# A change to a kernel

A Trainium2 kernel in raw Bass. Each change is traced through the code before it is run; then its result is given, and at the end why.

## The inputs

From the reference program:

~~~python
kernel_name = 'mk_early_fusion_embed_d2_tok_img1024_r4_a4c287'
~~~

The reference program's inputs, by name, type and shape:

~~~text
x: float32 [32, 3, 96, 96]
x_txt: int32 [32, 77]
L0_tok_W: float32 [768, 256]
L0_tok_b: float32 [256]
L0_tok_cls_token: float32 [1, 1, 256]
L0_txt_emb: float32 [8000, 256]
L0_txt_pos_emb: float32 [512, 256]
L0_txt_ln1_g: float32 [256]
L0_txt_ln1_b: float32 [256]
L0_txt_ln2_g: float32 [256]
L0_txt_ln2_b: float32 [256]
L0_txt_ln3_g: float32 [256]
L0_txt_ln3_b: float32 [256]
L0_txt_Wq: float32 [256, 1024]
L0_txt_bq: float32 [1024]
L0_txt_Wk: float32 [256, 1024]
L0_txt_bk: float32 [1024]
L0_txt_Wv: float32 [256, 1024]
L0_txt_bv: float32 [1024]
L0_txt_Wo: float32 [1024, 256]
L0_txt_bo: float32 [256]
L0_txt_W1: float32 [256, 1024]
L0_txt_b1: float32 [1024]
L0_txt_W2: float32 [1024, 256]
L0_txt_b2: float32 [256]
L0_attn_W_qkv: float32 [2048, 256]
L0_attn_conv_w: float32 [2048, 1, 4]
L0_attn_W_z: float32 [1024, 256]
L0_attn_W_b: float32 [16, 256]
L0_attn_W_a: float32 [16, 256]
L0_attn_dt_bias: float32 [16]
L0_attn_A_log: float32 [16]
L0_attn_norm_weight: float32 [64]
L0_attn_W_out: float32 [256, 1024]
L0_ffn_gate_w: float32 [32, 256]
L0_ffn_w_gate_up: float32 [32, 256, 256]
L0_ffn_w_down: float32 [32, 128, 256]
L0_ffn_shared_w_gate_up: float32 [256, 256]
L0_ffn_shared_w_down: float32 [128, 256]
L1_attn_W_in: float32 [256, 1024]
L1_attn_conv_w: float32 [512, 1, 4]
L1_attn_conv_b: float32 [512]
L1_attn_W_xproj: float32 [512, 33]
L1_attn_A_log: float32 [512, 16]
L1_attn_D: float32 [512]
L1_attn_W_out: float32 [512, 256]
L1_ffn_proj: float32 [256, 16]
L1_ffn_C1: float32 [16, 128]
L1_ffn_Win1: float32 [257, 128]
L1_ffn_Wout1: float32 [1024, 128]
L1_ffn_C2: float32 [16, 128]
L1_ffn_Win2: float32 [1025, 128]
L1_ffn_Wout2: float32 [256, 128]
~~~

## The kernel

This version passes the check below. Parts that the changes do not touch are left out, as marked.

~~~python
from contextlib import ExitStack
import concourse.bass as bass
from concourse import mybir
F32 = mybir.dt.float32
I32 = mybir.dt.int32
U32 = mybir.dt.uint32
ALU = mybir.AluOpType
ACT = mybir.ActivationFunctionType
AX_X = mybir.AxisListType.X
B = 32
D = 256
KD = D // 128
NI = 36
NT = 77
S = 1 + NI + NT
# ... lines 16 to 21 left out
NE, TOPK, CAP = 32, 4, 256
SLOTS = NE * CAP
# ... lines 24 to 27 left out
GS = 4
class Chain:
# ... lines 30 to 35 left out
    def note(self, ins):
        self.n += 1
        ins.then_inc(self.sem, 1)
    def sync(self):
        self.eng.wait_ge(self.sem, self.n)
    def end(self):
        if self.n:
            self.eng.wait_ge(self.sem, self.n)
            self.eng.sem_clear(self.sem)
        self.n = 0
def bcast(ap, n):
    return ap.unsqueeze(2).to_broadcast([ap.shape[0], ap.shape[1], n])
class Core:
# ... lines 49 to 54 left out
    def gpsimd_dma_sem(self, name):
        return self.ctx.enter_context(self.nc.semaphore(name))
# ... lines 57 to 68 left out
    def keep(self, name, shape, dt=F32):
        return self.ctx.enter_context(self.nc.sbuf_tensor(name, shape, dt))
def constants(c, rows_x, hid):
    nc, dr = c.nc, c.dram
    c.zero_row = c.keep("zero_row", [128, D])
    c.zeros_out = c.ctx.enter_context(nc.semaphore("zeros_out"))
    c.ident = c.keep("ident", [128, 128])
    c.upto = c.keep("upto", [S, S])
    c.after = c.keep("after", [S, S])
    c.before = c.keep("before", [S, S])
# ... lines 79 to 158 left out
def text_attention(c, x1d, aT):
# ... lines 160 to 166 left out
    with ExitStack() as ctx:
        def sb(name, shape, dt=F32):
            return ctx.enter_context(nc.sbuf_tensor(name, shape, dt))
        w_qk, w_v = sb("w_qk", [128, KD, 2 * H * DH]), sb("w_v", [128, KD, H * DH])
        b_qk, b_v = sb("b_qk", [128, 16]), sb("b_v", [128, 8])
        pos, g1, b1 = (sb(n, [NT, D]) for n in ("pos", "ln1_g", "ln1_b"))
# ... lines 173 to 176 left out
        stats, mv, rstd = sb("stats", [NT, 6]), sb("mv", [NT, 2]), sb("rstd", [NT, 1])
        xT = [sb(f"xT{k}", [128, KD, P2]) for k in range(3)]
# ... lines 179 to 181 left out
        ps = ctx.enter_context(nc.psum_tensor("t_ps", [128, 8, 512], F32))
# ... lines 183 to 189 left out
        emb_in = [c.gpsimd_dma_sem(f"emb_in{k}") for k in range(2)]
        TW = 9
        with nc.Block() as block:
# ... lines 193 to 217 left out
            def _(pool):
                def gather(i):
                    if i >= 2:
                        pool.wait_ge(x0_ready, i - 1)
                    pool.indirect_dma_start(out=emb[i % 2][:, :], out_offset=None, in_=dr["L0_txt_emb"],
                                            in_offset=bass.IndirectOffsetOnAxis(ap=rows[:, i:i + 1], axis=0)).then_inc(emb_in[i % 2], 16)
# ... lines 224 to 226 left out
                for i in range(B):
                    pool.wait_ge(var_ready, i + 1)
                    pool.tensor_tensor(rstd[:, :], rstd[:, :], c.minus_half[0:NT, 0:1], ALU.pow).then_inc(rstd_ready, 1)
# ... lines 230 to 232 left out
            def _(dve):
                ch = Chain(dve, t_dve)
                def embed(i):
                    dve.wait_ge(emb_in[i % 2], 16 * (i // 2) + 16)
                    dve.tensor_tensor(x0[i % 2][:, :], emb[i % 2][:, :], pos[:, :], ALU.add).then_inc(x0_ready, 1)
# ... lines 238 to 240 left out
                    dve.tensor_scalar(rstd[:, :], mv[:, 1:2], LN_EPS, None, ALU.add).then_inc(var_ready, 1)
                    ch(dve.scalar_tensor_tensor(xg[i % 2][:, :], x0[i % 2][:, :], mv[:, 0:1], g1[:, :], ALU.subtract, ALU.mult))
                def affine(i):
# ... lines 244 to 247 left out
                    dve.scalar_tensor_tensor(x1[i % 2][:, :], xg[i % 2][:, :], rstd[:, :], b1[:, :], ALU.mult, ALU.add).then_inc(x1_ready, 1)
# ... lines 249 to 267 left out
                def normalise(i):
                    dve.wait_ge(exp_done, i + 1)
                    ch(dve.tensor_reduce(sums[:, :], pr[i % 2][:, :, :], AX_X, ALU.add))
                    ch(dve.reciprocal(inv[:, :], sums[:, :]))
                    dve.tensor_tensor(pr[i % 2][:, :, :], pr[i % 2][:, :, :], bcast(inv[:, :], NT), ALU.mult).then_inc(p_ready, 1)
# ... lines 273 to 307 left out
            def _(act):
                def xT_read(i):
                    act.wait_ge(x1_t, i + 1)
                    if i >= 6 and i % 2 == 0:
                        act.wait_ge(v_mm, 2 * (i - 4))
                    act.copy(xT[i // 2 % 3][:, :, (i % 2) * NT:(i % 2 + 1) * NT],
                             ps[:, 7, 0:KD * NT].rearrange("p (k t) -> p k t", k=KD)).then_inc(xT_ready, 1)
# ... lines 315 to 351 left out
            def _(pe):
                def turn(i):
                    pe.wait_ge(x1_ready, i + 1)
                    if i >= 4:
                        pe.wait_ge(v_ready, 2 * (i - 3) + 1)
                    elif i:
                        pe.wait_ge(xT_ready, i)
                    for k in range(KD):
                        last = pe.transpose(ps[:, 7, k * NT:(k + 1) * NT], x1[i % 2][:, k * 128:(k + 1) * 128], c.ident[0:NT, 0:NT])
                    last.then_inc(x1_t, 1)
# ... lines 362 to 456 left out
def text_mlp(c, x1d, aT, hid):
    nc, dr = c.nc, c.dram
    F = 4 * D
    FT = F // 128
    TP = 112
    U = 2 * TP
    UNITS = B * NT // U
    with ExitStack() as ctx:
        def sb(name, shape, dt=F32):
            return ctx.enter_context(nc.sbuf_tensor(name, shape, dt))
# ... lines 467 to 472 left out
        stats, mv, rstd = sb("m_stats", [TP, 2, 6]), sb("m_mv", [TP, 2, 2]), sb("m_rstd", [TP, 2])
        stats3, mv3, rstd3 = sb("m_stats3", [TP, 2, 6]), sb("m_mv3", [TP, 2, 2]), sb("m_rstd3", [TP, 2])
        xT, hT = sb("m_xT", [128, KD, U]), [sb(f"m_hT{k}", [128, FT, U]) for k in range(2)]
        o = [sb(f"m_o{k}", [TP, 2, D]) for k in range(2)]
        ps = ctx.enter_context(nc.psum_tensor("m_ps", [128, 8, 512], F32))
# ... lines 478 to 498 left out
        with nc.Block() as block:
# ... lines 500 to 529 left out
            def _(pool):
                for m in range(UNITS):
                    pool.wait_ge(var2_ready, m + 1)
                    pool.tensor_tensor(rstd[:, :], rstd[:, :], c.minus_half[0:TP, 0:2], ALU.pow).then_inc(rstd2_ready, 1)
# ... lines 534 to 536 left out
            def _(dve):
# ... lines 538 to 542 left out
                def attended(m):
# ... lines 544 to 549 left out
                    dve.tensor_scalar(rstd[:, :], mv[:, :, 1], LN_EPS, None, ALU.add).then_inc(var2_ready, 1)
# ... lines 551 to 591 left out
            def _(act):
                def xT_read(m):
                    act.wait_ge(x3_t, m + 1)
                    if m:
                        act.wait_ge(h_mm, 4 * m)
                    for k in range(KD):
                        act.activation(xT[:, k, :], ps[:, 2, k * U:(k + 1) * U], ACT.Identity, bias=o3[:, k:k + 1],
                                       scale=g3[:, k:k + 1]).then_inc(xT_ready, 1)
# ... lines 600 to 614 left out
            def _(pe):
# ... lines 616 to 623 left out
                def turn(m):
                    pe.wait_ge(x3_ready, m + 1)
                    if m:
                        pe.wait_ge(xT_ready, 2 * m)
                    for k in range(KD):
                        for u in range(2):
                            last = pe.transpose(ps[:, 2, k * U + u * TP:k * U + (u + 1) * TP], x3[:, u, k * 128:(k + 1) * 128],
                                                c.ident[0:TP, 0:TP])
                    last.then_inc(x3_t, 1)
# ... lines 633 to 659 left out
def prepare(c, hid, xts, gates):
    nc, dr = c.nc, c.dram
    GROUPS = B // GS
    L = GS * S
    with ExitStack() as ctx:
        def sb(name, shape, dt=F32):
            return ctx.enter_context(nc.sbuf_tensor(name, shape, dt))
        w_ab, bias, coef = sb("w_ab", [128, KD, 2 * H]), sb("ab_bias", [S, H]), sb("ab_coef", [S, 2 * H])
        hs = [sb(f"g_h{n}", [S, GS, D]) for n in range(2)]
        stats, mv = sb("g_stats", [S, GS, 6]), [sb(f"g_mv{n}", [S, GS, 2]) for n in range(2)]
        rstd = [sb(f"g_rstd{n}", [S, GS]) for n in range(2)]
        xn, xT = [sb(f"g_xn{n}", [S, GS, D]) for n in range(2)], [sb(f"g_xT{n}", [128, KD, L]) for n in range(2)]
        soft = sb("g_soft", [S, B, 2 * H])
        ps = ctx.enter_context(nc.psum_tensor("g_ps", [128, 6, 512], F32))
# ... lines 674 to 678 left out
        with nc.Block() as block:
            @block.sync
            def _(sp):
# ... lines 682 to 692 left out
                for g in range(GROUPS):
# ... lines 694 to 697 left out
                    sp.dma_start(xts[:, :, g * L:(g + 1) * L], xT[g % 2][:, :, :]).then_inc(xT_out[g % 2], 16)
                for n in range(2):
                    sp.wait_ge(xT_out[n], 16 * (GROUPS // 2))
            @block.gpsimd
            def _(pool):
                for g in range(GROUPS):
                    pool.wait_ge(gvar_ready, g + 1)
                    pool.tensor_tensor(rstd[g % 2][:, :], rstd[g % 2][:, :], c.minus_half[0:S, 0:GS], ALU.pow).then_inc(grstd_ready, 1)
            @block.vector
            def _(dve):
                ch = Chain(dve, g_dve)
                def stat(g):
# ... lines 710 to 716 left out
                    dve.tensor_scalar(rstd[g % 2][:, :], mv[g % 2][:, :, 1], LN_EPS, None, ALU.add).then_inc(gvar_ready, 1)
                def scale(g):
# ... lines 719 to 743 left out
                dve.wait_ge(ab_read, 2 * GROUPS)
# ... lines 745 to 754 left out
            def _(act):
                ch = Chain(act, g_act)
                for g in range(GROUPS):
# ... lines 758 to 761 left out
                    act.copy(xT[g % 2][:, :, :], ps[:, 2 * (g % 2):2 * (g % 2) + 2, 0:L]).then_inc(gxT_ready, 1)
                act.wait_ge(gw_in, 64)
                act.activation(coef[:, 0:H], coef[:, 0:H], ACT.Exp).then_inc(log1p_done, 1)
                act.wait_ge(ab_read, 2 * GROUPS)
# ... lines 766 to 770 left out
            def _(pe):
                pe.wait_ge(gw_in, 64)
                def turn(g):
                    pe.wait_ge(gxn_ready, g + 1)
                    if g >= 2:
                        pe.wait_ge(gxT_ready, g - 1)
                    for k in range(KD):
                        for s in range(GS):
                            last = pe.transpose(ps[:, 2 * (g % 2) + k, s * S:(s + 1) * S], xn[g % 2][:, s, k * 128:(k + 1) * 128],
                                                c.ident[0:S, 0:S])
                        last.then_inc(g_t, 1)
                def gate(g):
# ... lines 783 to 807 left out
def delta_net(c, hid, xts):
    nc, dr = c.nc, c.dram
    CT, TAPS = 16, 4
    BW, NB = 32, 4
    W = 2 * S
# ... lines 813 to 821 left out
    with ExitStack() as ctx:
        def sb(name, shape, dt=F32):
            return ctx.enter_context(nc.sbuf_tensor(name, shape, dt))
# ... lines 825 to 828 left out
        xT, xz = sb("d_xT", [128, KD, W]), sb("d_xz", [128, KD, W])
# ... lines 830 to 842 left out
        ps = ctx.enter_context(nc.psum_tensor("d_ps", [128, 8, 512], F32))
# ... lines 844 to 872 left out
        with nc.Block() as block:
            @block.sync
            def _(sp):
                def load_x(r):
                    need(sp, qkv_mm, r.n * 8)
                    sp.sem_inc(sp_gate, 1)
                    sp.dma_start(xT[:, :, :], xts[:, :, bass.ds(r.n * W, W)]).then_inc(xT_in, 16)
                def store_h(r, s):
                    sp.wait_ge(h_r, r.n * 2 + s + 1)
                    sp.sem_inc(sp_gate, 1)
                    sp.dma_start(hid[bass.ds(r.sample(s), 1)].rearrange("b s d -> (b s) d"), h[s][:, :]).then_inc(h_out[s], 16)
                def blocks_out(p, s):
                    sp.wait_ge(nt_r, p.n * 8 + 4 * s + 4)
                    sp.sem_inc(sp_gate, 1)
# ... lines 887 to 890 left out
                def iteration(p, a=True, proj=True, z=True, d=True):
                    if d:
                        r = p.shift(-2)
                        for s in range(2):
                            need(sp, h_out[s], r.n * 16)
                            sp.sem_inc(sp_gate, 1)
                            sp.dma_start(h[s][:, :], hid[bass.ds(r.sample(s), 1)].rearrange("b s d -> (b s) d")).then_inc(h_in[s], 16)
# ... lines 898 to 901 left out
                    if z:
# ... lines 903 to 908 left out
                        sp.sem_inc(sp_gate, 1)
                        sp.wait_ge(x_clear, r.n * 2 + 2)
                        sp.sem_inc(sp_gate, 1)
# ... lines 912 to 915 left out
                        sp.sem_inc(sp_gate, 1)
# ... lines 917 to 924 left out
                    if a:
                        need(sp, z_mm, p.n * 4)
                        sp.sem_inc(sp_gate, 1)
                        sp.dma_start(xz[:, :, :], xts[:, :, bass.ds(p.n * W, W)]).then_inc(xz_in, 16)
# ... lines 929 to 956 left out
            def _(pool):
# ... lines 958 to 968 left out
                def clear_x(r, s):
                    need(pool, o_mm, r.n * 4 - 2 + 2 * s)
                    pool.sem_inc(pool_gate, 1)
# ... lines 972 to 975 left out
                def mask_blocks(p):
                    pool.wait_ge(ue_in, p.n * 16 + 16)
                    pool.sem_inc(pool_gate, 1)
# ... lines 979 to 981 left out
                    pool.sem_inc(pool_gate, 1)
# ... lines 983 to 1008 left out
            def _(dve):
# ... lines 1010 to 1078 left out
                def silu(r, half):
                    y = yv[r.par] if half else yqk
                    y = y[:, :, :, :].rearrange("p c s t -> p (c s) t")
                    th = raw[:, 8 * half:8 * half + 8, :, TAPS - 1:].rearrange("p c s t -> p (c s) t")
                    dve.wait_ge(th_r, r.n * 2 + half + 1)
                    dve.scalar_tensor_tensor(y, th, 1.0, y, ALU.add, ALU.mult).then_inc(yy_r, 1)
# ... lines 1085 to 1154 left out
            def _(act):
# ... lines 1156 to 1166 left out
                def decay_terms(p, v):
                    s, u = divmod(v, 2)
                    for o in range(2):
                        need(act, dec_mm, p.n * 8 + 2 * v + o - 1)
                        for m in range(4):
                            head = 8 * u + 4 * (m // 2) + 2 * o + m % 2
                            last = act.activation(gl[o][:, m, :], c.upto[:, :], ACT.Copy,
                                                  scale=gates[:, bass.ds(p.sample(s), 1), head:head + 1].rearrange("p a h -> p (a h)"))
# ... lines 1175 to 1197 left out
                def tanh(r, half):
                    y = yv[r.par] if half else yqk
                    act.wait_ge(conv_r, r.n * 48 + 24 * half + 24)
                    act.activation(raw[:, 8 * half:8 * half + 8, :, TAPS - 1:].rearrange("p c s t -> p (c s) t"),
                                   y[:, :, :, :].rearrange("p c s t -> p (c s) t"), ACT.Tanh).then_inc(th_r, 1)
                def gate_tanh(r, n):
                    s = n // 2
                    act.wait_ge(z_mm, r.n * 4 + n + 1)
                    need(act, on_r, r.n * 2 - 1 + s)
                    act.activation(sz[s][:, (n % 2) * 512:(n % 2 + 1) * 512], ps[0:S, n % 2, :], ACT.Tanh).then_inc(thz_r, 1)
                def oT_read(r, s):
                    need(act, wo_mm, r.n * 2 + s)
                    for n in range(2):
                        act.wait_ge(ot_mm, r.n * 4 + 2 * s + n + 1)
                        act.activation(oT[:, 4 * n:4 * n + 4, :], ps[:, 6 + n, 0:4 * S].rearrange("p (k t) -> p k t", k=4),
                                       ACT.Copy, scale=gain[:, :]).then_inc(oT_r, 1)
# ... lines 1214 to 1293 left out
            def _(pe):
                def products(p, v):
                    s, u = divmod(v, 2)
                    if v == 0:
                        pe.wait_ge(yy_r, p.n * 2 + 1)
                        need(pe, xc_r, p.n * 8 - 8)
                    else:
                        pe.wait_ge(nt_r, p.n * 8 + 2 * v)
                        pe.wait_ge(qm_r, p.n * 4 + v)
                    for n in range(2):
                        for o in range(2):
                            k, r = 2 * u + n, DH * o
                            last = pe.matmul(ps[0:S, 2 + o, n * W:(n + 1) * W].rearrange("p (q t) -> p q t", q=2),
                                             yqk[r:r + DH, 4 + k, s, :], yqk[r:r + DH, k:k + 5:4, s, :], start=True, stop=True)
                            if n:
                                last.then_inc(kq_mm, 1)
# ... lines 1310 to 1342 left out
                def output_turn(r, s):
# ... lines 1344 to 1346 left out
                    for t in range(8):
                        last = pe.transpose(ps[:, 6 + t // 4, (t % 4) * S:(t % 4 + 1) * S], on[s][:, t * 128:(t + 1) * 128],
                                            c.ident[0:S, 0:S])
# ... lines 1350 to 1356 left out
                def values(r, a):
                    pe.wait_ge(yy_r, r.n * 2 + 2)
                    for m, (s, g) in enumerate(CHAINS):
# ... lines 1360 to 1365 left out
                        for t in range(4):
                            last = pe.matmul(ps[0:S, VBANK[m], t * 128:(t + 1) * 128], yv[r.par][:, 4 * g + t, s, :], c.ident[:, :],
                                             start=(t == 0), stop=True, is_transpose=True, skip_group_check=True)
                        last.then_inc(vt_mm, 1)
                def join(r, a):
                    for m, (s, g) in enumerate(CHAINS):
# ... lines 1372 to 1378 left out
                        pe.sem_inc(pe_gate, 1)
# ... lines 1380 to 1384 left out
                def inverse(r):
                    for m, (s, g) in enumerate(CHAINS):
# ... lines 1387 to 1389 left out
                        pe.sem_inc(pe_gate, 1)
# ... lines 1391 to 1395 left out
                def solve(r):
                    for q, rows in enumerate(HALVES):
                        if q:
                            for m, (s, g) in enumerate(CHAINS):
                                pe.wait_ge(xc_r, r.n * 8 + m + 1)
                                pe.sem_inc(pe_gate, 1)
# ... lines 1402 to 1405 left out
                        for m, (s, g) in enumerate(CHAINS):
# ... lines 1407 to 1410 left out
                            pe.sem_inc(pe_gate, 1)
# ... lines 1412 to 1422 left out
                def iteration(p, a=True, proj=True, z=True, d=True):
# ... lines 1424 to 1428 left out
                    def unit(v):
                        if a:
                            products(p, v)
# ... lines 1432 to 1451 left out
                        values(r, a)
                        join(r, a)
                        inverse(r)
                        solve(r)
                pe.wait_ge(dw_in, 16 * DW)
                pe.wait_ge(d_init, INIT + 1)
                first_turns(iteration)
                with pe.Fori(0, LOOPS) as j:
                    for k in range(2):
                        iteration(Pair(j, 4 + k))
                last_turns(iteration)
def group_stats(dve, ch, slots, stats, mv, rstd, var_ready):
    for s in range(GS):
        ch.note(dve.bn_stats(stats[:, s, :], slots[:, s, :]))
    ch.sync()
    for s in range(GS):
        ch.note(dve.bn_aggr(mv[:, s, :], stats[:, s, :]))
    ch.sync()
    dve.tensor_scalar(rstd[:, :], mv[:, :, 1], LN_EPS, None, ALU.add).then_inc(var_ready, 1)
def group_scale(dve, ch, slots, mv, rstd, xn, rstd_ready, n):
    dve.wait_ge(rstd_ready, n)
    for s in range(GS):
        last = dve.tensor_scalar(xn[:, s, :], slots[:, s, :], mv[:, s, 0:1], rstd[:, s:s + 1], ALU.subtract, ALU.mult)
        if s < GS - 1:
            ch.note(last)
    ch.sync()
    return last
def group_norm(dve, ch, slots, stats, mv, rstd, xn, var_ready, rstd_ready, n):
    group_stats(dve, ch, slots, stats, mv, rstd, var_ready)
    return group_scale(dve, ch, slots, mv, rstd, xn, rstd_ready, n)
def route(c, slots_all, gates_all, rows_x, hid):
    nc, dr = c.nc, c.dram
    with ExitStack() as ctx:
# ... lines 1485 to 1492 stand in the diff
        indexf, wts, wsum = sb("indexf", [S, GS, TOPK]), sb("wts", [S, GS, TOPK]), sb("wsum", [S, GS])
        hot, mine = sb("hot", [S, GS, TOPK, NE]), sb("mine", [S, GS, NE])
# ... lines 1495 to 1509 stand in the diff
            def _(sp):
                for g in range(GROUPS):
                    sp.dma_start(c.resid[:, g * GS + 1:(g + 1) * GS + 1, :],
                                 hid[g * GS:(g + 1) * GS].rearrange("b s d -> s b d")).then_inc(hid_in[g], 16)
                for dst, src in (
                    (w_gate[:, :, :], dr["L0_ffn_gate_w_t"].rearrange("(k p) n -> p k n", p=128)),
                    (w_gu[:, :, :], dr["L0_ffn_shared_w_gate_up"].rearrange("(k p) n -> p k n", p=128)),
                    (w_down[:, :], dr["L0_ffn_shared_w_down"]),
                ):
                    sp.dma_start(dst, src).then_inc(rw_in, 16)
            @block.gpsimd
            def _(pool):
                pool.iota(experts_row[:, :], [[1, NE]], base=0, channel_multiplier=0,
                          allow_small_or_imprecise_dtypes=True).then_inc(r_init, 1)
                pool.iota(base_row[:, :], [[CAP, NE]], base=-SLOTS, channel_multiplier=0,
# ... lines 1525 to 1567 stand in the diff
                    dve.tensor_tensor(wts[:, :, :], top[:, :, 0:TOPK], top[:, :, 0:1].to_broadcast([S, GS, TOPK]),
                                      ALU.subtract).then_inc(wexp_in, 1)
                    for s in range(GS):
                        ch.note(dve.max_index(index[:, s, :], top[:, s, :], logits[:, s, :]))
                    ch.sync()
                    ch(dve.tensor_copy(indexf[:, :, :], index[:, :, 0:TOPK]))
                    for s in range(GS):
# ... lines 1575 to 1593 stand in the diff
                    for s in range(GS):
                        ch.note(dve.tensor_tensor(hot2[:, s, :, :], hot[:, s, :, :],
                                                  pos[:, s, :].unsqueeze(1).to_broadcast([S, TOPK, NE]), ALU.mult))
# ... lines 1597 to 1664 stand in the diff
    IN = 4
    with ExitStack() as ctx:
        def sb(name, shape, dt=F32):
            return ctx.enter_context(nc.sbuf_tensor(name, shape, dt))
        def ring(name, n, shape):
            return [sb(f"{name}{k}", shape) for k in range(n)]
        w_gu, w_down, xe = ring("e_gu", IN, [128, KD, 256]), ring("e_down", IN, [128, D]), ring("e_x", IN, [128, R, D])
        xT, th, hT, ye = (ring("e_xT", 2, [128, KD, CAP]), ring("e_th", 2, [128, CAP]), ring("e_hT", 2, [128, CAP]),
                          ring("e_y", 2, [128, R, D]))
        zero = sb("e_zero", [1, D])
        ps = ctx.enter_context(nc.psum_tensor("e_ps", [128, 6, 512], F32))
        e_in = [c.sem(f"e_in{n}") for n in range(IN)]
        e_out = [c.sem(f"e_out{n}") for n in range(2)]
        (ezero, ezero_out, e_t, exT, e_gu_mm, eth, eg, eh, e_down_mm, ey) = (
            c.sem("e_" + n) for n in ("zero", "zero_out", "x_t", "xT_ready", "gu_mm", "tanh_done", "gate_ready", "h_ready",
                                      "down_mm", "y_ready"))
        rx = rows_x.rearrange("(e p r) d -> e p r d", p=128, r=R)
        ry = rows_y[0:SLOTS, :].rearrange("(e p r) d -> e p r d", p=128, r=R)
        wgu = dr["L0_ffn_w_gate_up"].rearrange("e (k p) n -> e p k n", p=128)
        with nc.Block() as block:
            @block.sync
            def _(sp):
                def load(e):
                    if e >= IN:
                        sp.wait_ge(e_down_mm, e - IN + 1)
                    sp.dma_start(xe[e % IN][:, :, :], rx[e]).then_inc(e_in[e % IN], 16)
                    sp.dma_start(w_gu[e % IN][:, :, :], wgu[e]).then_inc(e_in[e % IN], 16)
                    sp.dma_start(w_down[e % IN][:, :], dr["L0_ffn_w_down"][e]).then_inc(e_in[e % IN], 16)
                for e in range(IN):
                    load(e)
                sp.wait_ge(ezero, 1)
                sp.dma_start(rows_y[SLOTS:SLOTS + 1, :], zero[:, :]).then_inc(ezero_out, 16)
                for e in range(NE):
                    sp.wait_ge(ey, e + 1)
                    sp.dma_start(ry[e], ye[e % 2][:, :, :]).then_inc(e_out[e % 2], 16)
                    if e + IN < NE:
                        load(e + IN)
                for n in range(2):
                    sp.wait_ge(e_out[n], 16 * (NE // 2))
# ... lines 1704 to 1708 left out
            def _(act):
                def xT_read(e):
                    act.wait_ge(e_t, e + 1)
                    if e >= 2:
                        act.wait_ge(e_gu_mm, e - 1)
                    act.copy(xT[e % 2][:, :, :], ps[:, e % 2, :].rearrange("p (k t) -> p k t", k=KD)).then_inc(exT, 1)
                def gate_tanh(e):
                    act.wait_ge(e_gu_mm, e + 1)
                    if e >= 2:
                        act.wait_ge(eh, e - 1)
                    act.activation(th[e % 2][:, :], ps[:, 2 + e % 2, 0:CAP], ACT.Tanh, scale=0.5).then_inc(eth, 1)
                xT_read(0)
                xT_read(1)
                gate_tanh(0)
                for e in range(NE):
                    if e + 2 < NE:
                        xT_read(e + 2)
                    if e + 1 < NE:
                        gate_tanh(e + 1)
            @block.vector
            def _(dve):
                def gated(e):
                    dve.wait_ge(eth, e + 1)
                    dve.scalar_tensor_tensor(th[e % 2][:, :], th[e % 2][:, :], 1.0, ps[:, 2 + e % 2, 0:CAP],
# ... lines 1733 to 1736 left out
                    dve.scalar_tensor_tensor(hT[e % 2][:, :], th[e % 2][:, :], 0.5, ps[:, 2 + e % 2, CAP:2 * CAP],
                                             ALU.mult, ALU.mult).then_inc(eh, 1)
                gated(0)
                for e in range(NE):
                    if e + 1 < NE:
# ... lines 1742 to 1747 left out
            def _(pe):
                def turn(e):
                    pe.wait_ge(e_in[e % IN], 48 * (e // IN) + 48)
                    if e >= 2:
                        pe.wait_ge(exT, e - 1)
                    for k in range(KD):
                        for r in range(R):
                            last = pe.transpose(ps[:, e % 2, k * CAP + r * 128:k * CAP + (r + 1) * 128],
                                                xe[e % IN][:, r, k * 128:(k + 1) * 128], c.ident[:, :])
                    last.then_inc(e_t, 1)
                def gate_up(e):
                    pe.wait_ge(exT, e + 1)
                    if e >= 2:
                        pe.wait_ge(eh, e - 1)
                    for h in range(2):
                        for k in range(KD):
                            last = pe.matmul(ps[:, 2 + e % 2, h * CAP:(h + 1) * CAP], w_gu[e % IN][:, k, h * 128:(h + 1) * 128],
                                             xT[e % 2][:, k, :], start=(k == 0), stop=(k == KD - 1))
                    last.then_inc(e_gu_mm, 1)
                turn(0)
                turn(1)
                gate_up(0)
                for e in range(NE):
                    if e + 2 < NE:
                        turn(e + 2)
                    if e + 1 < NE:
                        gate_up(e + 1)
# ... lines 1775 to 1777 left out
                    for r in range(R):
                        last = pe.matmul(ps[:, 4 + e % 2, r * D:(r + 1) * D], hT[e % 2][:, r * 128:(r + 1) * 128], w_down[e % IN][:, :],
                                         start=True, stop=True)
                    last.then_inc(e_down_mm, 1)
def state_mixer(c, slots_all, gates_all, rows_y):
    nc, dr = c.nc, c.dram
    CT, TAPS, N = 4, 4, 16
    L = GS * S
    with ExitStack() as ctx:
        def sb(name, shape, dt=F32):
            return ctx.enter_context(nc.sbuf_tensor(name, shape, dt))
        w_in, w_x, w_out = sb("s_w_in", [128, KD, 1024]), sb("s_w_x", [128, CT, 2 * N + 1]), sb("s_w_out", [128, CT, D])
        taps, cbias, skip = sb("s_taps", [128, CT, TAPS]), sb("s_cbias", [128, CT]), sb("s_skip", [128, CT])
        row, eo = sb("s_row", [S, GS, TOPK], U32), sb("s_eo", [S, GS * TOPK, D])
        stats, mv, rstd = sb("s_stats", [S, GS, 6]), sb("s_mv", [S, GS, 2]), sb("s_rstd", [S, GS])
        xn, xT = sb("s_xn", [S, GS, D]), sb("s_xT", [128, KD, L])
        raw = sb("s_raw", [128, CT, GS, TAPS - 1 + S])
        y, th = sb("s_y", [128, CT, L]), sb("s_th", [128, CT, L])
# ... lines 1796 to 1799 left out
        ps = ctx.enter_context(nc.psum_tensor("s_ps", [128, 8, 512], F32))
# ... lines 1801 to 1807 left out
        s_eo = c.gpsimd_dma_sem("s_eo_in")
        SW = 6
        with nc.Block() as block:
# ... lines 1811 to 1822 left out
            def _(pool):
                pool.memset(raw[:, :, :, 0:TAPS - 1], 0.0).then_inc(s_init, 1)
                with pool.Fori(0, B // GS) as g:
                    pool.wait_ge(s_row, g + 1)
                    pool.wait_ge(s_used, g + 1)
                    pool.sem_inc(s_gate, 1)
                    for s in range(GS):
                        for k in range(TOPK):
                            pool.indirect_dma_start(
                                out=eo[:, s * TOPK + k, :], out_offset=None, in_=rows_y,
                                in_offset=bass.IndirectOffsetOnAxis(ap=row[:, s, k:k + 1], axis=0)).then_inc(s_eo, 16)
                    pool.wait_ge(svar, g + 1)
                    pool.tensor_tensor(rstd[:, :], rstd[:, :], c.minus_half[0:S, 0:GS], ALU.pow).then_inc(srstd, 1)
            @block.vector
            def _(dve):
# ... lines 1838 to 1842 left out
                dve.sem_inc(s_used, 1)
                dve.sem_inc(sadd, 1)
                dve.tensor_copy(row[:, :, :], slots_all[:, 0:GS, :]).then_inc(s_row, 1)
                def add_routed(g):
                    slots = c.resid[:, bass.ds(g * GS + 1, GS), :]
                    dve.wait_ge(s_eo, g * (16 * GS * TOPK) + 16 * GS * TOPK)
# ... lines 1849 to 1854 left out
                    dve.sem_inc(s_used, 1)
                    dve.tensor_copy(row[:, :, :], slots_all[:, bass.ds(g * GS + GS, GS), :]).then_inc(s_row, 1)
                def norm(g):
                    slots = c.resid[:, bass.ds(g * GS + 1, GS), :]
                    group_norm(dve, ch, slots, stats, mv, rstd, xn, svar, srstd, g + 1).then_inc(sxn, 1)
                def mix(g, last_group):
                    for t in range(CT):
# ... lines 1862 to 1864 left out
                        for k in range(1, TAPS):
                            ins = dve.scalar_tensor_tensor(yt, raw[:, t, :, k:k + S], taps[:, t, k:k + 1], yt, ALU.mult, ALU.add)
# ... lines 1867 to 1873 left out
                    for t in range(CT):
                        dve.wait_ge(sth, g * 4 + t + 1)
                        dve.scalar_tensor_tensor(y[:, t, :], th[:, t, :], 1.0, y[:, t, :], ALU.add, ALU.mult).then_inc(syy, 1)
# ... lines 1877 to 1887 left out
                    dve.sem_inc(sbc, 1)
# ... lines 1889 to 1898 left out
                    for n in range(2):
                        dve.wait_ge(so_mm, g * 2 + n + 1)
                        two = c.resid[:, bass.ds(g * GS + 1 + 2 * n, 2), :]
                        dve.tensor_tensor(two, two, ps[0:S, 2 + n, :].rearrange("p (s d) -> p s d", s=2), ALU.add).then_inc(sadd, 1)
# ... lines 1903 to 1910 left out
            def _(act):
                ch = Chain(act, s_act)
                with act.Fori(0, B // GS) as g:
                    act.wait_ge(s_t, g * 2 + 2)
                    act.copy(xT[:, :, :], ps[:, 0:2, 0:L]).then_inc(sxT, 1)
# ... lines 1916 to 1918 left out
                    for t in range(CT):
                        act.wait_ge(in_mm, g * 8 + 4 + t + 1)
                        act.activation(sz[:, t, :], ps[:, 4 + t, 0:L], ACT.Tanh, scale=0.5).then_inc(sthz, 1)
                    for t in range(CT):
                        act.wait_ge(sy, g * 4 + t + 1)
                        act.activation(th[:, t, :], y[:, t, :], ACT.Tanh, scale=0.5).then_inc(sth, 1)
# ... lines 1925 to 1987 left out
def factorised_mlp(c, out):
    nc, dr = c.nc, c.dram
    E, R, OT = 16, 128, 8
    L = GS * S
    G = B // GS
    with ExitStack() as ctx:
        def sb(name, shape, dt=F32):
            return ctx.enter_context(nc.sbuf_tensor(name, shape, dt))
# ... lines 1996 to 1998 left out
        stats, mv, rstd = sb("f_stats", [S, GS, 6]), sb("f_mv", [S, GS, 2]), sb("f_rstd", [S, GS])
        xn, xT = [sb(f"f_xn{n}", [S, GS, D]) for n in range(2)], [sb(f"f_xT{n}", [128, KD, L]) for n in range(2)]
# ... lines 2001 to 2007 left out
        hT = sb("f_hT", [128, OT, L])
        o = sb("f_o", [S, 2, GS // 2, D])
        ps = ctx.enter_context(nc.psum_tensor("f_ps", [128, 8, 512], F32))
# ... lines 2011 to 2020 left out
        with nc.Block() as block:
# ... lines 2022 to 2042 left out
            def _(pool):
                def norm_power(j):
                    pool.wait_ge(fvar, j + 1)
                    pool.tensor_tensor(rstd[:, :], rstd[:, :], c.minus_half[0:S, 0:GS], ALU.pow).then_inc(frstd, 1)
# ... lines 2047 to 2071 left out
            def _(dve):
                ch = Chain(dve, f_dve)
                def norm(j):
# ... lines 2075 to 2081 left out
                    dve.tensor_scalar(rstd[:, :], mv[:, :, 1], LN_EPS, None, ALU.add).then_inc(fvar, 1)
# ... lines 2083 to 2195 left out
            def _(act):
                def xT_read(j):
                    act.wait_ge(f_t, 2 * j + 2)
                    if j >= 2:
                        act.wait_ge(z1_mm, j - 1)
                        act.wait_ge(a_mm, j - 1)
                    act.copy(xT[j % 2][:, :, :], ps[:, 0:2, 0:L]).then_inc(fxT, 1)
# ... lines 2203 to 2210 left out
                for i in range(G):
# ... lines 2212 to 2218 left out
                    for t in range(OT):
# ... lines 2220 to 2222 left out
                        act.activation(hT[:, t, :], ps[:, 4 + t % 4, 0:L], ACT.Gelu).then_inc(fh, 1)
# ... lines 2224 to 2226 left out
            def _(pe):
                def turn(j):
                    pe.wait_ge(fxn, j + 1)
                    if j:
                        pe.wait_ge(fxT, j)
                    if j >= 3:
                        pe.wait_ge(fo, 2 * (j - 2))
                    for k in range(KD):
                        for s in range(GS):
                            last = pe.transpose(ps[:, k, s * S:(s + 1) * S], xn[j % 2][:, s, k * 128:(k + 1) * 128], c.ident[0:S, 0:S])
                        last.then_inc(f_t, 1)
                def logits(j):
# ... lines 2239 to 2303 left out
def routed(c, rows_x, hid):
    nc = c.nc
    rows_y = nc.dram_tensor("rows_y", (SLOTS + 1, D), F32, kind="Internal").ap()
    with ExitStack() as ctx:
        slots_all = ctx.enter_context(nc.sbuf_tensor("slots_all", [S, B + GS, TOPK], U32))
        gates_all = ctx.enter_context(nc.sbuf_tensor("gates_all", [S, B, TOPK], F32))
# ... lines 2310 to 2312 left out
def program(nc, dram, out):
    with ExitStack() as ctx:
        c = Core(nc, ctx, dram)
        rows_x = nc.dram_tensor("rows_x", (SLOTS, D), F32, kind="Internal").ap()
# ... lines 2317 to 2322 left out
        with nc.sbuf_tensor("attended_t", [128, 8, B * NT], F32) as aT:
# ... lines 2324 to 2326 left out
        c.resid = c.keep("resid", [S, B + 2, D])
# ... lines 2328 to 2355 left out
~~~

## The check

Each version is built for the chip and then run in the instruction-level simulator with its race detector on. The run must end, and the outputs must be finite and agree with the reference within bounds. A version can fail by a data race, a semaphore race, a deadlock, NaN or inf, wrong values, a read of memory that it has not written, or a refusal by the build. The simulator fills memory that was never written with NaN and refuses most reads of bytes that still belong to an earlier tile.

## Change 1, to the kernel above

~~~diff
--- before.py
+++ after.py
@@ -1485,8 +1485,8 @@
         def sb(name, shape, dt=F32):
             return ctx.enter_context(nc.sbuf_tensor(name, shape, dt))
         w_gate, w_gu, w_down = sb("w_gate", [128, KD, NE]), sb("w_sgu", [128, KD, 256]), sb("w_sdown", [128, D])
-        stats, mv, rstd = sb("r_stats", [S, GS, 6]), sb("r_mv", [S, GS, 2]), sb("r_rstd", [S, GS])
-        xn, xT = [sb(f"r_xn{p}", [S, GS, D]) for p in range(2)], sb("r_xT", [128, KD, GS * S])
+        stats, mv, rstd = sb("r_stats", [S, GS, 6]), [sb(f"r_mv{p}", [S, GS, 2]) for p in range(2)], sb("r_rstd", [S, GS])
+        xn, xT = [sb(f"r_xn{p}", [S, GS, D]) for p in range(3)], sb("r_xT", [128, KD, GS * S])
         th, hT = sb("r_th", [128, GS * S]), sb("r_hT", [128, GS * S])
         experts_row, base_row = sb("experts_row", [S, NE]), sb("base_row", [S, NE])
         logits, top, index = sb("logits", [S, GS, NE]), sb("top", [S, GS, 8]), sb("index", [S, GS, 8], U32)
@@ -1495,15 +1495,16 @@
         hot2 = sb("hot2", [S, GS, TOPK, NE])
         carry, pos = sb("carry", [S, NE]), sb("pos_in", [S, GS, NE])
         within = sb("within", [S, GS, NE])
-        slotf, slot = sb("slotf", [S, GS, TOPK]), [sb(f"slot{p}", [S, GS, TOPK], U32) for p in range(2)]
+        slotf, slot = sb("slotf", [S, GS, TOPK]), [sb(f"slot{p}", [S, GS, TOPK], U32) for p in range(3)]
         GROUPS = B // GS
+        PER = 16 * GS * TOPK
         ps = ctx.enter_context(nc.psum_tensor("r_ps", [128, 8, 512], F32))
         (rw_in, r_init, rvar, rrstd, rxn, r_t, rxT, r_mm, rth, rh, r_down, radd, wexp_in, wexp, mine_r, cnt_mm, slot_r, r_dve,
-         r_gate, r_free) = (
+         r_logits, gu_mm, cnt_read) = (
             c.sem("r_" + n) for n in ("w_in", "init", "var_ready", "rstd_ready", "xn_ready", "x_t", "xT_ready", "mm",
                                       "tanh_done", "h_ready", "down_mm", "added", "wexp_in", "wexp_done", "mine_ready",
-                                      "count_mm", "slot_ready", "dve", "gate", "free"))
-        scat = c.gpsimd_dma_sem("scattered")
+                                      "count_mm", "slot_ready", "dve", "logits_read", "gu_mm", "count_read"))
+        scat = [c.gpsimd_dma_sem(f"scattered{p}") for p in range(3)]
         hid_in = [c.sem(f"r_hid_in{g}") for g in range(GROUPS)]
         with nc.Block() as block:
             @block.sync
@@ -1525,43 +1526,44 @@
                           allow_small_or_imprecise_dtypes=True).then_inc(r_init, 1)
                 pool.memset(carry[:, :], 0.0).then_inc(r_init, 1)
                 pool.memset(slots_all[:, B:, :], 0).then_inc(r_init, 1)
-                pool.sem_inc(r_free, 2)
-                pool.wait_ge(c.zeros_out, 16 * (SLOTS // 2048))
-                pool.sem_inc(r_gate, 1)
                 def power(g):
                     pool.wait_ge(rvar, g + 1)
                     pool.tensor_tensor(rstd[:, :], rstd[:, :], c.minus_half[0:S, 0:GS], ALU.pow).then_inc(rrstd, 1)
-                def scatter(g, p):
+                def scatter(g):
                     pool.wait_ge(slot_r, g + 1)
-                    pool.sem_inc(r_gate, 1)
                     for s in range(GS):
                         for k in range(TOPK):
                             pool.indirect_dma_start(
-                                out=rows_x, out_offset=bass.IndirectOffsetOnAxis(ap=slot[p][:, s, k:k + 1], axis=0),
-                                in_=xn[p][:, s, :], in_offset=None, bounds_check=SLOTS - 1, oob_is_err=False).then_inc(scat, 16)
-                    pool.wait_ge(scat, g * (16 * GS * TOPK) + 16 * GS * TOPK)
-                    pool.sem_inc(r_free, 1)
+                                out=rows_x, out_offset=bass.IndirectOffsetOnAxis(ap=slot[g % 3][:, s, k:k + 1], axis=0),
+                                in_=xn[g % 3][:, s, :], in_offset=None, bounds_check=SLOTS - 1, oob_is_err=False).then_inc(scat[g % 3], 16)
                 power(0)
-                with pool.Fori(0, GROUPS // 2 - 1) as j:
-                    for p in range(2):
-                        power(j * 2 + p + 1)
-                        scatter(j * 2 + p, p)
-                power(GROUPS - 1)
-                for p in range(2):
-                    scatter(GROUPS - 2 + p, p)
+                power(1)
+                pool.wait_ge(c.zeros_out, 16 * (SLOTS // 2048))
+                for g in range(GROUPS):
+                    if g + 2 < GROUPS:
+                        power(g + 2)
+                    scatter(g)
+                for p in range(3):
+                    pool.wait_ge(scat[p], PER * len(range(p, GROUPS, 3)))
             @block.vector
             def _(dve):
                 ch = Chain(dve, r_dve)
                 dve.wait_ge(r_init, 4)
                 def group(g):
-                    return c.resid[:, bass.ds(g * GS + 1, GS), :]
-                def route_group(g, p, last_group=False):
-                    dve.wait_ge(r_free, g + 1)
-                    group_scale(dve, ch, group(g), mv, rstd, xn[p], rrstd, g + 1).then_inc(rxn, 1)
-                    if not last_group:
-                        group_stats(dve, ch, group(g + 1), stats, mv, rstd, rvar)
-                    dve.wait_ge(r_mm, g * 3 + 1)
-                    ch(dve.tensor_copy(logits[:, :, :], ps[0:S, 2, 0:GS * NE].rearrange("p (s e) -> p s e", s=GS)))
+                    return c.resid[:, g * GS + 1:(g + 1) * GS + 1, :]
+                def statistics(g):
+                    dve.wait_ge(hid_in[g], 16)
+                    group_stats(dve, ch, group(g), stats, mv[g % 2], rstd, rvar)
+                def normalise(g):
+                    if g >= 3:
+                        dve.wait_ge(scat[g % 3], g // 3 * PER)
+                    if g:
+                        dve.wait_ge(r_t, g * 2)
+                    group_scale(dve, ch, group(g), mv[g % 2], rstd, xn[g % 3], rrstd, g + 1).then_inc(rxn, 1)
+                def choose(g):
+                    dve.wait_ge(r_mm, g + 1)
+                    dve.tensor_copy(logits[:, :, :], ps[0:S, 2, 0:GS * NE].rearrange("p (s e) -> p s e", s=GS)).then_inc(r_logits, 1)
+                    dve.wait_ge(r_logits, g + 1)
                     for s in range(GS):
                         ch.note(dve.max(top[:, s, :], logits[:, s, :]))
                     ch.sync()
@@ -1575,19 +1577,20 @@
                         ch.note(dve.tensor_tensor(hot[:, s, :, :], bcast(indexf[:, s, :], NE),
                                                   experts_row[:, :].unsqueeze(1).to_broadcast([S, TOPK, NE]), ALU.is_equal))
                     ch.sync()
+                    if g:
+                        dve.wait_ge(cnt_mm, g)
                     dve.tensor_reduce(mine[:, :, :], hot[:, :, :, :].rearrange("p s k e -> p s e k"), AX_X, ALU.add).then_inc(mine_r, 1)
                     dve.wait_ge(wexp, g + 1)
                     ch(dve.tensor_reduce(wsum[:, :], wts[:, :, :], AX_X, ALU.add))
                     ch(dve.reciprocal(wsum[:, :], wsum[:, :]))
                     ch(dve.tensor_tensor(wts[:, :, :], wts[:, :, :], bcast(wsum[:, :], TOPK), ALU.mult))
-                    dve.wait_ge(rth, g + 1)
-                    ch(dve.scalar_tensor_tensor(th[:, :], th[:, :], 1.0, ps[:, 3, 0:GS * S], ALU.add, ALU.mult))
-                    dve.wait_ge(r_mm, g * 3 + 3)
-                    dve.scalar_tensor_tensor(hT[:, :], th[:, :], 0.5, ps[:, 4, 0:GS * S], ALU.mult, ALU.mult).then_inc(rh, 1)
+                def place(g):
                     dve.wait_ge(cnt_mm, g + 1)
                     for s in range(GS):
-                        ch.note(dve.tensor_tensor(pos[:, s, :], ps[0:S, 5, s * NE:(s + 1) * NE], carry[:, :], ALU.add))
+                        last = dve.tensor_tensor(pos[:, s, :], ps[0:S, 5, s * NE:(s + 1) * NE], carry[:, :], ALU.add)
+                        ch.note(last)
                         ch(dve.tensor_tensor(carry[:, :], carry[:, :], ps[0:S, 5, (GS + s) * NE:(GS + s + 1) * NE], ALU.add))
+                    dve.sem_inc(cnt_read, 1)
                     ch(dve.tensor_scalar(within[:, :, :], pos[:, :, :], float(CAP), None, ALU.is_lt))
                     ch(dve.tensor_tensor(pos[:, :, :], pos[:, :, :], base_row[:, :].unsqueeze(1).to_broadcast([S, GS, NE]), ALU.add))
                     ch(dve.tensor_tensor(pos[:, :, :], pos[:, :, :], within[:, :, :], ALU.mult))
@@ -1597,68 +1600,112 @@
                     ch.sync()
                     ch(dve.tensor_reduce(slotf[:, :, :], hot2[:, :, :, :], AX_X, ALU.add))
                     ch(dve.tensor_scalar(slotf[:, :, :], slotf[:, :, :], float(SLOTS), None, ALU.add))
-                    dve.tensor_copy(slot[p][:, :, :], slotf[:, :, :]).then_inc(slot_r, 1)
-                    ch.note(dve.tensor_copy(slots_all[:, bass.ds(g * GS, GS), :], slotf[:, :, :]))
+                    dve.tensor_copy(slot[g % 3][:, :, :], slotf[:, :, :]).then_inc(slot_r, 1)
+                    ch.note(dve.tensor_copy(slots_all[:, g * GS:(g + 1) * GS, :], slotf[:, :, :]))
                     ch.sync()
                     ch(dve.tensor_scalar(slotf[:, :, :], slotf[:, :, :], float(SLOTS), None, ALU.is_lt))
-                    ch(dve.tensor_tensor(gates_all[:, bass.ds(g * GS, GS), :], wts[:, :, :], slotf[:, :, :], ALU.mult))
+                    ch(dve.tensor_tensor(gates_all[:, g * GS:(g + 1) * GS, :], wts[:, :, :], slotf[:, :, :], ALU.mult))
+                def shared(g):
+                    dve.wait_ge(rth, g + 1)
+                    ch(dve.scalar_tensor_tensor(th[:, :], th[:, :], 1.0, ps[:, 3, 0:GS * S], ALU.add, ALU.mult))
+                    if g:
+                        dve.wait_ge(r_down, 2 * g)
+                    dve.scalar_tensor_tensor(hT[:, :], th[:, :], 0.5, ps[:, 4, 0:GS * S], ALU.mult, ALU.mult).then_inc(rh, 1)
+                def add_shared(g):
                     for n in range(2):
                         dve.wait_ge(r_down, g * 2 + n + 1)
-                        two = c.resid[:, bass.ds(g * GS + 1 + 2 * n, 2), :]
+                        two = c.resid[:, g * GS + 1 + 2 * n:g * GS + 3 + 2 * n, :]
                         dve.tensor_tensor(two, two, ps[0:S, 6 + n, :].rearrange("p (s d) -> p s d", s=2), ALU.add).then_inc(radd, 1)
-                    ch.end()
+                statistics(0)
+                normalise(0)
+                statistics(1)
                 for g in range(GROUPS):
-                    dve.wait_ge(hid_in[g], 16)
-                group_stats(dve, ch, group(0), stats, mv, rstd, rvar)
-                ch.end()
-                with dve.Fori(0, GROUPS // 2 - 1) as j:
-                    for p in range(2):
-                        route_group(j * 2 + p, p)
-                for p in range(2):
-                    route_group(GROUPS - 2 + p, p, last_group=p == 1)
+                    if g + 1 < GROUPS:
+                        normalise(g + 1)
+                    if g + 2 < GROUPS:
+                        statistics(g + 2)
+                    choose(g)
+                    shared(g)
+                    place(g)
+                    add_shared(g)
+                ch.sync()
             @block.scalar
             def _(act):
-                with act.Fori(0, B // GS) as g:
+                def xT_read(g):
                     act.wait_ge(r_t, g * 2 + 2)
+                    if g:
+                        act.wait_ge(gu_mm, g)
                     act.copy(xT[:, :, :], ps[:, 0:2, 0:GS * S]).then_inc(rxT, 1)
+                def gate_tanh(g):
+                    act.wait_ge(gu_mm, g + 1)
+                    if g:
+                        act.wait_ge(rh, g)
+                    act.activation(th[:, :], ps[:, 3, 0:GS * S], ACT.Tanh, scale=0.5).then_inc(rth, 1)
+                xT_read(0)
+                gate_tanh(0)
+                for g in range(GROUPS):
+                    if g + 1 < GROUPS:
+                        xT_read(g + 1)
                     act.wait_ge(wexp_in, g + 1)
                     act.activation(wts[:, :, :], wts[:, :, :], ACT.Exp).then_inc(wexp, 1)
-                    act.wait_ge(r_mm, g * 3 + 2)
-                    act.activation(th[:, :], ps[:, 3, 0:GS * S], ACT.Tanh, scale=0.5).then_inc(rth, 1)
+                    if g + 1 < GROUPS:
+                        gate_tanh(g + 1)
             @block.tensor
             def _(pe):
                 pe.wait_ge(rw_in, 48)
-                def products(g, p):
+                def turn(g):
                     pe.wait_ge(rxn, g + 1)
+                    if g:
+                        pe.wait_ge(rxT, g)
                     for k in range(KD):
                         for s in range(GS):
-                            last = pe.transpose(ps[:, k, s * S:(s + 1) * S], xn[p][:, s, k * 128:(k + 1) * 128], c.ident[0:S, 0:S])
+                            last = pe.transpose(ps[:, k, s * S:(s + 1) * S], xn[g % 3][:, s, k * 128:(k + 1) * 128], c.ident[0:S, 0:S])
                         last.then_inc(r_t, 1)
+                def gate_logits(g):
                     pe.wait_ge(rxT, g + 1)
+                    if g:
+                        pe.wait_ge(r_logits, g)
                     for s in range(GS):
                         for k in range(KD):
                             last = pe.matmul(ps[0:S, 2, s * NE:(s + 1) * NE], xT[:, k, s * S:(s + 1) * S], w_gate[:, k, :],
                                              start=(k == 0), stop=(k == KD - 1))
                     last.then_inc(r_mm, 1)
+                def gate_up(g):
+                    if g:
+                        pe.wait_ge(rh, g)
                     for n in range(2):
                         for k in range(KD):
                             last = pe.matmul(ps[:, 3 + n, 0:GS * S], w_gu[:, k, n * 128:(n + 1) * 128], xT[:, k, :],
                                              start=(k == 0), stop=(k == KD - 1))
-                        last.then_inc(r_mm, 1)
+                    last.then_inc(gu_mm, 1)
+                def counts(g):
                     pe.wait_ge(mine_r, g + 1)
+                    if g:
+                        pe.wait_ge(cnt_read, g)
                     pe.matmul(ps[0:S, 5, 0:GS * NE], c.before[:, :], mine[:, :, :].rearrange("p s e -> p (s e)"),
                               start=True, stop=True)
                     pe.matmul(ps[0:S, 5, GS * NE:2 * GS * NE], c.ones[:, :], mine[:, :, :].rearrange("p s e -> p (s e)"),
                               start=True, stop=True).then_inc(cnt_mm, 1)
+                def down(g):
                     pe.wait_ge(rh, g + 1)
+                    if g:
+                        pe.wait_ge(radd, 2 * g)
                     for s in range(GS):
                         last = pe.matmul(ps[0:S, 6 + s // 2, (s % 2) * D:(s % 2 + 1) * D], hT[:, s * S:(s + 1) * S], w_down[:, :],
                                          start=True, stop=True)
                         if s % 2:
                             last.then_inc(r_down, 1)
-                with pe.Fori(0, GROUPS // 2) as j:
-                    for p in range(2):
-                        products(j * 2 + p, p)
+                turn(0)
+                gate_logits(0)
+                gate_up(0)
+                for g in range(GROUPS):
+                    if g + 1 < GROUPS:
+                        turn(g + 1)
+                        gate_logits(g + 1)
+                    counts(g)
+                    down(g)
+                    if g + 1 < GROUPS:
+                        gate_up(g + 1)
 def experts(c, rows_x, rows_y):
     nc, dr = c.nc, c.dram
     R = CAP // 128
~~~

### Trace

1. The hunks in order.
 - Buffers: `mv` becomes two tiles, `xn` three, `slot` three.
 - Semaphores: `PER` is new; `r_gate`/`r_free` give way to `r_logits`, `gu_mm`, `cnt_read`; `scat` becomes three.
 - Pool: loop unrolled, powers run two ahead, the wait after each scatter is gone and a tail wait is added.
 - Vector: `route_group` is split into `statistics`, `normalise`, `choose`, `shared`, `place`, `add_shared`; register slices become static ones, and `ch.end()` becomes one last `ch.sync()`.
 - Scalar: `xT_read` and `gate_tanh` run one group ahead.
 - Tensor: `products` is split into `turn`, `gate_logits`, `gate_up`, `counts`, `down` on banks 0-1, 2, 3-4, 5, 6-7.

2. Counts. GROUPS = 8 and PER = 16*4*4 = 256. Pool's tail waits use ranges 0,3,6 / 1,4,7 / 2,5, giving 768, 768, 512. Group g issues 16 DMAs of +16 on `scat[g % 3]`, so the totals match. `r_init` still gets four increments: two iotas and two memsets. `r_mm` now rises once per group, and `choose` waits for g+1, which matches. Both halves of `gate_up` precede its single `gu_mm` increment.

3. May `xn[g % 3]` be overwritten too early? Its readers are PE's `turn(g-3)` and `scatter(g-3)`. `normalise(3)` waits `scat[0] >= 256` and `r_t >= 6`, meaning turns 0 to 2 are done. `normalise(6)` waits 512 on `scat[0]`, after groups 0 and 3; `normalise(7)` waits 512 on `scat[1]`, after groups 1 and 4. Could increments of a later group on the same semaphore fill the count? `scatter(3)` needs `slot_r >= 4`, which comes from `place(3)`, later on DVE than `normalise(3)`. So only group 0 can supply the 256. The Trainium skill's DMA page warns about two in-flight DMAs on one semaphore; here the wait is for the full sum of all issued, so it does not bite.

4. `slot[g % 3]` is written in `place(g)`, after `normalise(g)` had waited out `scatter(g-3)`. `scatter(g)` waits `slot_r >= g+1`. Its `xn` source was written before DVE waited `r_mm >= g+1`, which PE reached only after `rxn >= g+1`, so the read is ordered.

5. Rows of `rows_x`: scatters of different groups may now overlap. Do they write one row twice? `carry` hands each token a distinct position per expert, and overflow gets `SLOTS`, beyond `bounds_check=SLOTS - 1`, and is dropped. The rows are distinct, and 16 scatters already overlapped within a group. The zero fill is awaited by `c.zeros_out` before the first scatter. How many descriptors may be outstanding for this pattern is not numbered by the Trainium skill beyond a carveout; a little doubt stays.

6. `rstd` is single. DVE order: `statistics(0)`, `normalise(0)`, `statistics(1)`, `normalise(1)`, `statistics(2)`. Each `rstd` is consumed before the next write; Pool's pow is bracketed by `rvar` and `rrstd`. `mv`: `statistics(g+2)` writes `mv[g % 2]`, last read by `normalise(g)`, and DVE passes the `ch.sync()` waits of `statistics(g+1)` in between. `statistics(g)` waits `hid_in[g]`, and all eight groups are covered by 0, 1 and g+2.

7. Banks 0-1 and `xT`. `turn(g)` waits `rxT >= g`, so ACT has read group g-1. `xT_read(g)` waits `r_t >= 2g+2` and `gu_mm >= g`. On PE `gate_logits(g-1)` stands before `gate_up(g-1)`, and matmuls complete in program order by the TensorE page, so both readers of `xT` are done. At g = 7 ACT waits 16 and 7; both arrive.

8. Bank 2: `gate_logits(g)` waits `r_logits >= g`, raised by DVE's copy itself. DVE also waits `r_logits >= g+1` before `max`, closing the read after write on `logits`.

9. Banks 3-4, `th`, `hT`. `gate_tanh(g)` waits `gu_mm >= g+1` and `rh >= g`; the latter fires when DVE finished its last read of `th` and of bank 4. `gate_up(g)` waits `rh >= g`, and that increment follows the bank 3 read under `ch`, and ACT's bank 3 read through `rth`. The `hT` write waits `r_down >= 2g`, so both halves of `down(g-1)` have read it. `down(g)` waits `rh >= g+1`.

10. Bank 5. Does a sequencer increment, `dve.sem_inc(cnt_read, 1)`, fire too early? The PSUM page warns that such an increment does not mean completion. In the last trip `ch.note(last)` counts the `pos` add and the following `ch(...)` counts the carry add. The body of `Chain.__call__` is left out, but the code relies on it alone between dependent instructions, for instance `reciprocal` after `tensor_reduce`, so it must note and sync. Then DVE has waited for all eight adds before the increment. `counts(g)` waits `cnt_read >= g`. `mine` is rewritten only after `cnt_mm >= g`.

11. Banks 6-7: `down(g)` waits `radd >= 2g`, so both reads of the previous group are done. `add_shared` waits 2g+1 for bank 6 and 2g+2 for bank 7. It alters only `resid` rows of group g, whose last reader, `normalise(g)`, stood a whole trip earlier, with `ch` waits in between.

12. `wts`, `hot`, `indexf`: `choose(g)`, `shared(g)` and `place(g)` run before `choose(g+1)`, so place still finds its own group's values. ACT's Exp waits `wexp_in >= g+1`, and DVE waits `wexp` before summing.

13. Deadlock, first trip. DVE: `normalise(1)` needs `r_t 2` from `turn(0)` and `rrstd 2` from `power(1)`; `statistics(2)`; `choose(0)` needs `r_mm 1`, then `wexp 1`. ACT: `xT_read(0)`, `gate_tanh(0)`, `xT_read(1)` needing `turn(1)`, which needs `rxn 2`, already given, then Exp. PE: `gate_logits(1)` needs `r_logits 1` and `rxT 2`, then `counts(0)` needs `mine_r 1`, `down(0)` needs `rh 1`. DVE's `shared(0)` needs only `rth 1`; `place(0)` needs `cnt_mm 1`, `add_shared(0)` needs `r_down 2`. No cycle.

14. Middle trip, g = 2: Pool does `power(4)` before `scatter(2)`. DVE's `normalise(3)` needs `rrstd 4` (Pool's trip 1) and `scat[0] 256` (trip 0); `statistics(4)` frees `power(4)`. Trip 1 of Pool needs `statistics(3)`, which DVE issues before `place(1)`. Last trip, g = 7: no lookahead on any engine, and waits 8, 8, 16 are reached.

15. `r_dve` now climbs for the whole block, about 48 per group, near 400; `scat` reaches 768. No clear races, as none remains. How `c.sem` recycles semaphores is in left-out lines. Space: one more 4 KiB `xn` copy plus under 100 bytes; growth is small after `attended_t` closed. Static slices and operands remain legal.

16. Weighing: every shared buffer and bank has a wait that matches its last reader. The riskiest new access is DVE's rewrite of `xn[g % 3]` beside in-flight scatters, closed by `dve.wait_ge(scat[g % 3], g // 3 * PER)`; next is bank 5 behind `cnt_read`, closed by the chained carry add. The remaining doubt is semaphore recycling and outstanding descriptors. The forecast is that the version will pass.

Verdict before the run: it passes the check (chance of passing: 88 in 100).

### Result

The version passed the check. It also gave the right result on a Trainium2 chip.

## Why change 1 passed

A near version failed with a semaphore race:

~~~text
SemaphoreRace: DVE (I-18584) waits for semaphore $255 scattered >= 256, which can be met by Pool (I-17963) (incremented it to 16), Pool (I-17966) (incremented it to 32), Pool (I-17969) (incremented it to 48), Pool (I-17972) (incremented it to 64), Pool (I-17975) (incremented it to 80), Pool (I-17978) (incremented it to 96), Pool (I-17981) (incremented it to 112), Pool (I-17984) (incremented it to 128), Pool (I-17987) (incremented it to 144), Pool (I-17990) (incremented it to 160), Pool (I-17993) (incremented it to 176), Pool (I-17996) (incremented it to 192), Pool (I-17999) (incremented it to 208), Pool (I-18002) (incremented it to 224), Pool (I-18005) (incremented it to 240), Pool (I-18008) [cut]
~~~

From that version to this one:

~~~diff
--- before.py
+++ after.py
@@ -1496,5 +1496,5 @@
         carry, pos = sb("carry", [S, NE]), sb("pos_in", [S, GS, NE])
         within = sb("within", [S, GS, NE])
-        slotf, slot = sb("slotf", [S, GS, TOPK]), [sb(f"slot{p}", [S, GS, TOPK], U32) for p in range(2)]
+        slotf, slot = sb("slotf", [S, GS, TOPK]), [sb(f"slot{p}", [S, GS, TOPK], U32) for p in range(3)]
         GROUPS = B // GS
         PER = 16 * GS * TOPK
@@ -1505,5 +1505,5 @@
                                       "tanh_done", "h_ready", "down_mm", "added", "wexp_in", "wexp_done", "mine_ready",
                                       "count_mm", "slot_ready", "dve", "logits_read", "gu_mm", "count_read"))
-        scat = c.gpsimd_dma_sem("scattered")
+        scat = [c.gpsimd_dma_sem(f"scattered{p}") for p in range(3)]
         hid_in = [c.sem(f"r_hid_in{g}") for g in range(GROUPS)]
         with nc.Block() as block:
@@ -1535,6 +1535,6 @@
                         for k in range(TOPK):
                             pool.indirect_dma_start(
-                                out=rows_x, out_offset=bass.IndirectOffsetOnAxis(ap=slot[g % 2][:, s, k:k + 1], axis=0),
-                                in_=xn[g % 3][:, s, :], in_offset=None, bounds_check=SLOTS - 1, oob_is_err=False).then_inc(scat, 16)
+                                out=rows_x, out_offset=bass.IndirectOffsetOnAxis(ap=slot[g % 3][:, s, k:k + 1], axis=0),
+                                in_=xn[g % 3][:, s, :], in_offset=None, bounds_check=SLOTS - 1, oob_is_err=False).then_inc(scat[g % 3], 16)
                 power(0)
                 power(1)
@@ -1544,5 +1544,6 @@
                         power(g + 2)
                     scatter(g)
-                pool.wait_ge(scat, GROUPS * PER)
+                for p in range(3):
+                    pool.wait_ge(scat[p], PER * len(range(p, GROUPS, 3)))
             @block.vector
             def _(dve):
@@ -1556,5 +1557,5 @@
                 def normalise(g):
                     if g >= 3:
-                        dve.wait_ge(scat, (g - 2) * PER)
+                        dve.wait_ge(scat[g % 3], g // 3 * PER)
                     if g:
                         dve.wait_ge(r_t, g * 2)
@@ -1600,7 +1601,5 @@
                     ch(dve.tensor_reduce(slotf[:, :, :], hot2[:, :, :, :], AX_X, ALU.add))
                     ch(dve.tensor_scalar(slotf[:, :, :], slotf[:, :, :], float(SLOTS), None, ALU.add))
-                    if g >= 2:
-                        dve.wait_ge(scat, (g - 1) * PER)
-                    dve.tensor_copy(slot[g % 2][:, :, :], slotf[:, :, :]).then_inc(slot_r, 1)
+                    dve.tensor_copy(slot[g % 3][:, :, :], slotf[:, :, :]).then_inc(slot_r, 1)
                     ch.note(dve.tensor_copy(slots_all[:, g * GS:(g + 1) * GS, :], slotf[:, :, :]))
                     ch.sync()
~~~

The easiest place to break is the reuse of `xn[g % 3]` while Pool's scatters still read it. Pool no longer waits after each group, so two groups' DMAs can be in flight. Now `dve.wait_ge(scat[g % 3], g // 3 * PER)` counts one slot's semaphore. At `normalise(3)` it needs 256 on `scat[0]`, and only group 0's 16 DMAs of 16 exist there: `scatter(3)` needs `slot_r` 4 from `place(3)`, later on DVE. The wait therefore means that all of group 0 has landed.

The near version had one `scat`. Its first wait, `(g - 2) * PER` = 256 at `normalise(3)`, comes after `place(1)` released `scatter(1)`, so parts of groups 0 and 1 can sum to 256. The message names "scattered >= 256". `place(2)` asked for `(g - 1) * PER`, also 256. The message does not say which wait I-18584 is; likely `normalise(3)`, which is earlier. Three `slot` tiles let the second wait go: `normalise(g)` has already waited out `scatter(g-3)`.

The rule is the DMA page's: two DMAs in flight on one semaphore can fill each other's count, so one semaphore per in-flight slot. The message applies it. The old kernel's one `scat` was protected by Pool's wait for each group's full count before the next scatter.

The trace in hindsight. Step 3 decided it: it asked whether later increments could fill the count and closed that with `place(3)` being later on DVE than `normalise(3)`. Step 4 closed the `slot` reuse the same way. The recount agrees: 256 per group, tail waits 768, 768 and 512, and 48 chained `r_dve` increments per group, 384 in all. Step 10 rested on the left-out body of `Chain.__call__`, and step 15 left semaphore recycling to unseen lines; the simulator pass shows no race from either. Step 5's doubt about outstanding descriptors is answered by the correct chip run, and only for this kernel.

To carry over. When a wait after each batch of DMAs is removed so that batches overlap, check that every threshold can be met only by the batch it guards and the batches before it. Give each in-flight slot its own semaphore, and check that the slot's next batch is issued only after that wait, or after the increments that the wait counts.
